# A change to a kernel

A Trainium2 kernel in raw Bass. Each change is traced through the code before it is run; then its result is given, and at the end why.

## The inputs

The reference program's inputs, by name, type and shape:

~~~text
L0_attn_x: float32 [16, 512, 256]
L0_attn_time_decay: float32 [256]
L0_attn_time_first: float32 [256]
L0_attn_time_mix_k: float32 [1, 1, 256]
L0_attn_time_mix_v: float32 [1, 1, 256]
L0_attn_time_mix_r: float32 [1, 1, 256]
L0_attn_Wk: float32 [256, 256]
L0_attn_Wv: float32 [256, 256]
L0_attn_Wr: float32 [256, 256]
L0_attn_Wo: float32 [256, 256]
L0_ffn_dw_kernel: float32 [256, 1, 3]
L0_ffn_dw_bias: float32 [256]
L0_ffn_pw_w: float32 [256, 256]
L0_ffn_pw_b: float32 [256]
L0_ffn_router_w: float32 [8, 256]
L0_ffn_router_b: float32 [8]
L0_ffn_expert_w: float32 [8, 256, 256]
L0_ffn_expert_b: float32 [8, 256]
L0_ffn_out_w: float32 [256, 256]
L0_ffn_out_b: float32 [256]
L0_ffn_norm_w: float32 [256]
L0_ffn_ff_down_w: float32 [64, 256]
L0_ffn_ff_down_b: float32 [64]
L0_ffn_ff_up_w: float32 [256, 64]
L0_ffn_ff_up_b: float32 [256]
~~~

## The kernel

This version passes the check below. Parts that the changes do not touch are left out, as marked.

~~~python
from contextlib import ExitStack
import concourse.bass as bass
from concourse import mybir
F32 = mybir.dt.float32
F16 = mybir.dt.float16
AX_X = mybir.AxisListType.X
ALU = mybir.AluOpType
ACT = mybir.ActivationFunctionType
P = 128
NEG_INF = -1e38
LN_EPS = 1e-5
RMS_EPS = 1e-6
WSCALE = 64.0
VECS = ["time_decay", "time_first", "mix_k", "mix_v", "mix_r", "conv0", "conv1", "conv2", "conv_b", "pw_b"]
class Signal:
    def __init__(self, sem, per):
        self.sem, self.per = sem, per
    def at(self, seq, n=None):
        return self.per * seq + (self.per if n is None else n)
    def rises(self, seq, n):
        value = self.at(seq, n)
        return not isinstance(value, int) or value > 0
def build(nc, x, vecs, w_attn, w_pw, w_router, w_expert, w_out, w_down, w_up, b_rows, b_down, norm_w, out):
    B, T, C = x.shape
    H = C // P
    NT = T // P
    NE = w_router.shape[1]
    HID = w_down.shape[1]
    NG = NE * C // T
    EPG = NE // NG
    RB, UB, OB = NE * C, NE * C + NE, NE * C + NE + C
    NROW = OB + C
    NV = len(VECS)
    with ExitStack() as ctx:
        def sb(name, shape, dt=F32):
            return ctx.enter_context(nc.sbuf_tensor(name, shape, dt))
        def ps(name, shape):
            return ctx.enter_context(nc.psum_tensor(name, shape, F32))
        def sig(name, per):
            return Signal(ctx.enter_context(nc.semaphore(name)), per)
# ... lines 41 to 52 left out
        wul = sb("wul", [HID + 2, C], F16)
        wrout = sb("wrout", [P, H, NE])
        wrh = sb("wrh", [P, H, NE], F16)
        wrl = sb("wrl", [P, H, NE], F16)
        weh = sb("weh", [P, H, NE * C], F16)
        wel = sb("wel", [P, H, NE * C], F16)
        BP = 8
        bias = sb("bias", [BP, NROW // BP])
# ... lines 61 to 67 left out
        ident16 = sb("ident16", [P, P], F16)
        rank = sb("rank", [P, NT, NE])
        minus_half = sb("minus_half", [P, NT])
        sqrt_c = sb("sqrt_c", [P, NT])
# ... lines 72 to 112 left out
        x1l = sb("x1l", [P, H, T], F16)
        lg = sb("lg", [P, NT, NE])
        lg2 = sb("lg2", [P, NT, NE])
        hit = sb("hit", [P, 2, NT, NE])
        top = sb("top", [P, 2, NT])
        first = sb("first", [P, 2, NT])
        gap = sb("gap", [P, NT])
        th = sb("th", [P, NT])
        w12 = sb("w12", [P, 2, NT])
        sel = sb("sel", [P, 2, NT, NE])
        rw = sb("rw", [P, NT, NE])
        NY = 8
        ye = sb("ye", [P, NY, T])
        wstage = ye[:].rearrange("p (h y) t -> p h (y t)", h=H)
        comb = sb("comb", [P, NT, C])
        combt = sb("combt", [P, H, T])
        sq = sb("sq", [P, C])
# ... lines 130 to 159 left out
        rstd1_ready = sig("rstd1_ready", 4)
        xn1_ready = sig("xn1_ready", NT)
        t1_done = sig("t1_done", 2)
        xt1_ready = sig("xt1_ready", 2)
        faded = [sig("faded_" + m, 2) for m in "kvr"]
        mixed = sig("mixed", 6)
        kvr_done = sig("kvr_done", 6)
        k_ready = sig("k_ready", 2)
        v_ready = sig("v_ready", 2)
        tr_ready = sig("tr_ready", 2)
        p_ready = sig("p_ready", 2)
        diffs = sig("diffs", 3)
        e1_ready = sig("e1_ready", 2)
        e2_ready = sig("e2_ready", 1)
        sg_ready = sig("sg_ready", 2)
        wkv = sig("wkv", 10)
        rwkv_ready = sig("rwkv_ready", 1)
        ln_ready = sig("ln_ready", 1)
        rec_ready = sig("rec_ready", 1)
        wo_done = sig("wo_done", 2)
        xres_in = sig("xres_in", 16)
        x2_ready = sig("x2_ready", 2)
        stats2 = sig("stats2", NT)
        moments2 = sig("moments2", 7)
        rstd2_ready = sig("rstd2_ready", 4)
        xn2_ready = sig("xn2_ready", NT)
        t2_done = sig("t2_done", 2)
        xt2_ready = sig("xt2_ready", 2)
        tap_ready = sig("tap_ready", 2)
        conv = sig("conv", 4)
        pw_done = sig("pw_done", 2)
        s1_ready = sig("s1_ready", 2)
        x1_ready = sig("x1_ready", 2)
        x1h_ready = sig("x1h_ready", 2)
        x1l_ready = sig("x1l_ready", 2)
        routed = sig("routed", 1)
        logits_read = sig("logits_read", 1)
        picks = sig("picks", 11)
        route = sig("route", 5)
        tanh_ready = sig("tanh_ready", 1)
        expert_done = sig("expert_done", NT * NG)
        ye_ready = sig("ye_ready", NT * NG)
        combined = sig("combined", NT * NE)
        t3_done = sig("t3_done", NT)
        combt_ready = sig("combt_ready", NT)
        moe_done = sig("moe_done", 2)
        ms_ready = sig("ms_ready", NT)
        rms_ready = sig("rms_ready", 6)
        h_ready = sig("h_ready", NT)
        xh_ready = sig("xh_ready", 1)
        x2t_ready = sig("x2t_ready", 1)
        t4_done = sig("t4_done", 2)
        ht_ready = sig("ht_ready", 2)
        down_done = sig("down_done", 1)
        ffg_ready = sig("ffg_ready", 1)
        ffh_ready = sig("ffh_ready", 2)
        ffl_ready = sig("ffl_ready", 1)
        up_done = sig("up_done", 2)
        y_ready = sig("y_ready", 2)
        stored = sig("stored", 16)
        x_tok = x.rearrange("b (t p) c -> b p t c", p=P)
        out_tok = out.rearrange("b (t p) c -> b p t c", p=P)
        WKV_AT = {3: 5, 5: 6, 7: 7, 8: 8, 10: 9}
        EARLY_CONST = 5
        BIAS_CONST = 6
        DVE_CONST = BIAS_CONST + 3
        def on(seq):
            return not isinstance(seq, int) or 0 <= seq < B
        def is_first(seq):
            return isinstance(seq, int) and seq == 0
        def dram_seq(ap, seq):
            return ap[bass.ds(seq, 1)].rearrange("a p t c -> p (a t) c")
        def schedule(eng, body, between={}):
            for g in range(-4, 1):
                body(g, g + 1, g + 2, g + 3, g + 4)
                if g in between:
                    between[g]()
            with eng.Fori(1, B - 5) as g:
                body(g, g + 1, g + 2, g + 3, g + 4)
            for g in range(B - 5, B):
                body(g, g + 1, g + 2, g + 3, g + 4)
        block = ctx.enter_context(nc.Block())
        @block.sync
        def _(sp):
            halves = lambda w: w.rearrange("(h p) c -> p h c", p=P)
            sp.dma_start(xa[:], dram_seq(x_tok, 0)).then_inc(x_in.sem, 16)
            sp.dma_start(vec[:], vecs).then_inc(vecs_in.sem, 16)
            for h in range(H):
                sp.dma_start(wstage[:, h], w_expert[h * P:(h + 1) * P, :]).then_inc(stage_in[h].sem, 16)
            sp.dma_start(wa[:], w_attn.rearrange("m (h p) c -> p m h c", p=P)).then_inc(attn_w_in.sem, 16)
            sp.dma_start(wpw[:], halves(w_pw)).then_inc(small_w_in.sem, 16)
            sp.dma_start(wrout[:], halves(w_router)).then_inc(small_w_in.sem, 16)
            sp.dma_start(wout[:], halves(w_out)).then_inc(small_w_in.sem, 16)
            for part in (slice(0, HID), slice(HID, 2 * HID)):
                sp.dma_start(wdown[:, :, part], halves(w_down)).then_inc(small_w_in.sem, 16)
                sp.dma_start(wup[part, :], w_up).then_inc(small_w_in.sem, 16)
                sp.dma_start(bdown[part, :], b_down).then_inc(small_w_in.sem, 16)
            sp.dma_start(normw[:], norm_w.to_broadcast([P, C])).then_inc(small_w_in.sem, 16)
            spread = lambda cols: cols.rearrange("a (p k) -> (a p) k", p=BP)
            sp.dma_start(bias[:, 0:OB // BP], spread(b_rows[:, 0:OB])).then_inc(bias_in.sem, 16)
            sp.dma_start(bias[:, OB // BP:], spread(b_rows[:, OB:])).then_inc(bias_in.sem, 16)
            def body(g, f, b, a, n):
                if on(n + 1):
                    if on(n):
                        sp.wait_ge(xn1_ready.sem, xn1_ready.at(n))
                    sp.dma_start(xa[:], dram_seq(x_tok, n + 1)).then_inc(x_in.sem, 16)
                if on(a):
                    if on(b):
                        sp.wait_ge(x2_ready.sem, x2_ready.at(b))
                    sp.dma_start(xres[:], dram_seq(x_tok, a)).then_inc(xres_in.sem, 16)
                if on(g):
                    sp.wait_ge(y_ready.sem, y_ready.at(g))
                    sp.dma_start(dram_seq(out_tok, g), yo[:]).then_inc(stored.sem, 16)
            def gather_biases():
                sp.wait_ge(dve_const.sem, BIAS_CONST)
                sp.wait_ge(pool_const.sem, pool_const.per)
                for row, part in ((0, bias_h), (1, bias_l)):
                    for c0, c1 in ((0, OB), (OB, NROW)):
                        sp.dma_start(brow[row:row + 1, c0:c1].rearrange("a (p k) -> a p k", p=BP),
                                     part[:, c0 // BP:c1 // BP]).then_inc(brow_in.sem, 16)
                sp.wait_ge(brow_in.sem, 16 * 4)
                sp.dma_start(wul[HID:HID + 2, :], brow[0:2, UB:UB + C]).then_inc(brow_in.sem, 16)
# ... lines 282 to 284 left out
        def _(pool):
# ... lines 286 to 296 left out
            nc.gpsimd.memset(brow[:], 0.0).then_inc(pool_const.sem, 1)
            for e in range(NE):
                ins = nc.gpsimd.memset(rank[:, :, e:e + 1], float(NE - e))
            ins.then_inc(pool_const.sem, 1)
            pool.wait_ge(pool_const.sem, pool_const.per - 2)
# ... lines 302 to 327 left out
            def inverse_rms(seq, i):
                t = slice(2 * i, 2 * i + 2)
                pool.wait_ge(ms_ready.sem, ms_ready.at(seq, 2 * i + 2))
                if on(seq - 1):
                    pool.wait_ge(rms_ready.sem, rms_ready.at(seq - 1))
                    pool.wait_ge(h_ready.sem, h_ready.at(seq - 1))
                nc.gpsimd.tensor_tensor(msv[:, t], ms[:, t], rms_eps_c[:, t], ALU.add).then_inc(rms_ready.sem, 1)
                pool.wait_ge(rms_ready.sem, rms_ready.at(seq, 3 * i + 1))
                nc.gpsimd.tensor_tensor(msp[:, t], msv[:, t], minus_half[:, t], ALU.pow).then_inc(rms_ready.sem, 1)
                pool.wait_ge(rms_ready.sem, rms_ready.at(seq, 3 * i + 2))
                nc.gpsimd.tensor_tensor(rms[:, t], msp[:, t], sqrt_c[:, t], ALU.mult).then_inc(rms_ready.sem, 1)
            def body(g, f, b, a, n):
                if on(g):
                    inverse_rms(g, 1)
                if on(n):
                    rstd(n, st1, mo1, pw1, rstd1, shift1, stats1, moments1, rstd1_ready, xn1_ready)
                if on(b):
                    rstd(b, st2, mo2, pw2, rstd2, shift2, stats2, moments2, rstd2_ready, xn2_ready)
                if on(f):
                    inverse_rms(f, 0)
            schedule(pool, body)
        @block.tensor
        def _(te):
            def transpose_all(src, done):
                for h in range(H):
                    for t in range(NT):
                        mm = nc.tensor.transpose(pt[:, h, t * P:(t + 1) * P], src[:, t, h * P:(h + 1) * P], ident[:])
                    mm.then_inc(done.sem, 1)
            def product(dst, weight, m, src, done):
                for h in range(H):
                    mm = nc.tensor.matmul(dst, weight[:, h, m * P:(m + 1) * P], src[:, h, :],
                                          start=h == 0, stop=h == H - 1)
                mm.then_inc(done.sem, 1)
            def body(g, f, b, a, n):
                draining = on(f) and not on(a)
                def experts(t, groups=range(NG)):
                    tok = slice(t * P, (t + 1) * P)
                    for grp in groups:
                        i = t * NG + grp
                        if ye_ready.rises(f, i - 1):
                            te.wait_ge(ye_ready.sem, ye_ready.at(f, i - 1))
                        dst, cols = pe[:, i % 2, :], slice(grp * T, (grp + 1) * T)
                        nc.tensor.matmul(dst, ones2[:], brow[:, cols], start=True, stop=False)
                        for h in range(H):
                            nc.tensor.matmul(dst, x1h[:, h, tok], weh[:, h, cols], start=False, stop=False)
                            nc.tensor.matmul(dst, x1h[:, h, tok], wel[:, h, cols], start=False, stop=False)
                            mm = nc.tensor.matmul(dst, x1l[:, h, tok], weh[:, h, cols], start=False, stop=h == H - 1)
                        mm.then_inc(expert_done.sem, 1)
                def turn_combined(seq, t):
                    te.wait_ge(combined.sem, combined.at(seq, NE * (t + 1)))
                    if t < 2:
                        if on(n):
                            te.wait_ge(xt1_ready.sem, xt1_ready.at(n, t + 1))
                        if on(g):
                            te.wait_ge(ffg_ready.sem, ffg_ready.at(g))
                        if t == 1 and on(b):
                            te.wait_ge(xt2_ready.sem, xt2_ready.at(b, 2))
                    else:
                        te.wait_ge(combt_ready.sem, combt_ready.at(seq, t - 1))
                        if on(seq + 1):
                            te.wait_ge(xt2_ready.sem, xt2_ready.at(seq + 1, t - 1))
                    for h in range(H):
                        mm = nc.tensor.transpose(pt[:, t % 2, h * P:(h + 1) * P], comb[:, t, h * P:(h + 1) * P],
                                                 ident[:])
                    mm.then_inc(t3_done.sem, 1)
                def mix_out(seq, i):
                    if on(seq + 1):
                        te.wait_ge(x2_ready.sem, x2_ready.at(seq + 1, i + 1))
                    if on(seq - 1):
                        te.wait_ge(y_ready.sem, y_ready.at(seq - 1, i + 1))
                    for t in range(2 * i, 2 * i + 2):
                        tok = slice(t * P, (t + 1) * P)
                        te.wait_ge(combt_ready.sem, combt_ready.at(seq, t + 1))
                        dst = po[:, i, t % 2, :]
                        nc.tensor.matmul(dst, ones2[:], brow[:, OB:OB + C], start=True, stop=False)
                        for h in range(H):
                            part = dst[:, h * P:(h + 1) * P]
                            nc.tensor.matmul(part, x1h[:, h, tok], ident16[:], start=False, stop=False)
                            nc.tensor.matmul(part, x1l[:, h, tok], ident16[:], start=False, stop=False)
                        for h in range(H):
                            mm = nc.tensor.matmul(dst, combt[:, h, tok], wout[:, h, :], start=False, stop=h == H - 1)
                    mm.then_inc(moe_done.sem, 1)
                def turn_front():
                    te.wait_ge(xn1_ready.sem, xn1_ready.at(n))
                    if on(g):
                        te.wait_ge(ffg_ready.sem, ffg_ready.at(g))
                    if on(a):
                        te.wait_ge(xt1_ready.sem, xt1_ready.at(a))
                    if on(f):
                        te.wait_ge(xt2_ready.sem, xt2_ready.at(f))
                    transpose_all(xn1, t1_done)
                def project():
                    te.wait_ge(rwkv_ready.sem, rwkv_ready.at(b))
                    for i in range(2):
                        if on(g):
                            te.wait_ge(h_ready.sem, h_ready.at(g, 2 * i + 2))
                        if on(f):
                            te.wait_ge(x2_ready.sem, x2_ready.at(f, i + 1))
                        for t in range(2 * i, 2 * i + 2):
                            for h in range(H):
                                mm = nc.tensor.matmul(po[:, i, t % 2, :], rwkv[:, h, t * P:(t + 1) * P], wo2[:, h, :],
                                                      start=h == 0, stop=h == H - 1)
                        mm.then_inc(wo_done.sem, 1)
                def turn_proj():
                    te.wait_ge(xn2_ready.sem, xn2_ready.at(b))
                    if on(f):
                        te.wait_ge(combt_ready.sem, combt_ready.at(f, 1))
                    if on(n):
                        te.wait_ge(xt1_ready.sem, xt1_ready.at(n))
                    transpose_all(xn2, t2_done)
                def pointwise(half):
                    te.wait_ge(conv.sem, conv.at(f))
                    if on(a):
                        te.wait_ge(tr_ready.sem, tr_ready.at(a, half + 1))
                    else:
                        te.wait_ge(logits_read.sem, logits_read.at(g))
                        if on(b):
                            te.wait_ge(tr_ready.sem, tr_ready.at(b, half + 1))
                    product(pk[:, half, :], wpw, half, cv, pw_done)
                def feed_up():
                    te.wait_ge(ffh_ready.sem, ffh_ready.at(g))
                    te.wait_ge(ffl_ready.sem, ffl_ready.at(g))
                    for i in range(2):
                        if on(b):
                            te.wait_ge(x2_ready.sem, x2_ready.at(b, i + 1))
                        for t in range(2 * i, 2 * i + 2):
                            dst = po[:, i, t % 2, :]
                            nc.tensor.matmul(dst, ffs[:, t * P:(t + 1) * P], wuh[:], start=True, stop=False)
                            mm = nc.tensor.matmul(dst, ffh[:, t * P:(t + 1) * P], wul[:], start=False, stop=True)
                        mm.then_inc(up_done.sem, 1)
# ... lines 458 to 478 left out
                if draining:
                    pointwise(1)
                if on(b) and not on(f):
                    project()
                if on(a):
                    te.wait_ge(mixed.sem, mixed.at(a))
                    for half in range(H):
                        te.wait_ge(v_ready.sem, v_ready.at(a, half + 1))
                        product(pk[:, half, :], wa[:, 2], half, xr, kvr_done)
                if on(f) and not draining:
                    pointwise(0)
                if on(g):
# ... lines 491 to 496 left out
                    transpose_all(hh, t4_done)
                if on(f) and not draining:
                    pointwise(1)
                if on(g):
# ... lines 501 to 504 left out
                    mm.then_inc(down_done.sem, 1)
                if on(b) and on(f):
                    project()
                if on(f):
# ... lines 509 to 516 left out
                    for t in range(NT):
                        tok = slice(t * P, (t + 1) * P)
                        dst = pk[:, 0, t * NE:(t + 1) * NE]
                        nc.tensor.matmul(dst, ones2[:], brow[:, RB:RB + NE], start=True, stop=False)
                        for h in range(H):
                            nc.tensor.matmul(dst, x1h[:, h, tok], wrh[:, h, :], start=False, stop=False)
# ... lines 523 to 544 left out
            def for_attention():
                te.wait_ge(attn_w_in.sem, 16)
            def for_projection():
                te.wait_ge(dve_const.sem, 1)
            def for_pointwise():
                te.wait_ge(small_w_in.sem, small_w_in.per)
            te.wait_ge(pool_const.sem, pool_const.per)
            te.wait_ge(early_const.sem, EARLY_CONST)
            schedule(te, body, {-4: for_attention, -3: for_projection, -2: for_pointwise})
        @block.scalar
        def _(act):
            act.wait_ge(vecs_in.sem, 16)
            act.activation(decay[:], vec[:, 0, :], ACT.Exp).then_inc(decay_exp.sem, 1)
            act.wait_ge(early_const.sem, EARLY_CONST)
            def body(g, f, b, a, n):
                draining = on(f) and not on(a)
                def fade(m, h):
                    act.wait_ge(xt1_ready.sem, xt1_ready.at(n, h + 1))
                    if on(a):
                        act.wait_ge(kvr_done.sem, kvr_done.at(a, H * (m + 1)))
                    act.activation((xk, xv, xr)[m][:, h, :], xt1[:, h, 0:T], ACT.Identity,
                                   scale=keep[:, m, h:h + 1]).then_inc(faded[m].sem, 1)
                def pointwise_silu(h):
                    act.wait_ge(pw_done.sem, pw_done.at(f, h + 1))
                    if on(g):
                        act.wait_ge(x1l_ready.sem, x1l_ready.at(g))
                    act.activation(x1[:, h, :], pk[:, h, :], ACT.Silu, bias=vec[:, 9, h:h + 1]).then_inc(s1_ready.sem, 1)
                def normalise(seq, src, rs, shift, dst, rstd_ready, ready, turned, tiles):
                    act.wait_ge(rstd_ready.sem, rstd_ready.at(seq))
                    if on(seq - 1):
                        act.wait_ge(turned.sem, turned.at(seq - 1))
                    for t in tiles:
                        act.activation(dst[:, t, :], src[:, t, :], ACT.Identity, scale=rs[:, t:t + 1],
                                       bias=shift[:, t:t + 1]).then_inc(ready.sem, 1)
                def normalise_front(tiles):
                    normalise(n, xa, rstd1, shift1, xn1, rstd1_ready, xn1_ready, t1_done, tiles)
                def normalise_proj(tiles):
                    normalise(b, x2, rstd2, shift2, xn2, rstd2_ready, xn2_ready, t2_done, tiles)
                def silus(t, groups):
                    for grp in groups:
                        i = t * NG + grp
                        act.wait_ge(expert_done.sem, expert_done.at(f, i + 1))
                        if combined.rises(f, EPG * (i + 1 - NY)):
                            act.wait_ge(combined.sem, combined.at(f, EPG * (i + 1 - NY)))
                        act.activation(ye[:, i % NY, :], pe[:, i % 2, :], ACT.Silu,
                                       scale=1.0 / WSCALE).then_inc(ye_ready.sem, 1)
                def copy_combined(seq, t):
                    act.wait_ge(t3_done.sem, t3_done.at(seq, t + 1))
                    if on(seq - 1):
                        act.wait_ge(moe_done.sem, moe_done.at(seq - 1))
                    act.copy(combt[:, :, t * P:(t + 1) * P],
                             pt[:, t % 2, 0:C].rearrange("p (h k) -> p h k", h=H)).then_inc(combt_ready.sem, 1)
                def squares(seq, i):
                    act.wait_ge(moe_done.sem, moe_done.at(seq, i + 1))
                    if on(seq - 1):
                        act.wait_ge(rms_ready.sem, rms_ready.at(seq - 1))
                    for t in range(2 * i, 2 * i + 2):
                        if ms_ready.rises(seq, t):
                            act.wait_ge(ms_ready.sem, ms_ready.at(seq, t))
                        act.activation(sq[:], po[:, i, t % 2, :], ACT.Square,
                                       accum_out=ms[:, t:t + 1]).then_inc(ms_ready.sem, 1)
                def reciprocal():
                    act.wait_ge(wkv.sem, wkv.at(b, 6))
                    act.activation(den[:], den[:], ACT.Ln, bias=one[:, 0:1]).then_inc(ln_ready.sem, 1)
                    act.wait_ge(ln_ready.sem, ln_ready.at(b))
                    act.activation(den[:], den[:], ACT.Exp, scale=-1.0).then_inc(rec_ready.sem, 1)
                def copy_k():
                    for h in range(H):
                        act.wait_ge(kvr_done.sem, kvr_done.at(a, h + 1))
                        if on(b):
                            act.wait_ge(diffs.sem, diffs.at(b))
                        act.copy(kk[:, h, :], pk[:, h, :]).then_inc(k_ready.sem, 1)
                def copy_v():
                    for h in range(H):
                        act.wait_ge(kvr_done.sem, kvr_done.at(a, H + h + 1))
                        if on(b):
                            act.wait_ge(wkv.sem, wkv.at(b))
                        act.copy(vv[:, h, :], pk[:, h, :]).then_inc(v_ready.sem, 1)
                def exponentials():
                    act.wait_ge(diffs.sem, diffs.at(a, 1))
                    for h in range(H):
                        act.activation(fd[:, h, :], fd[:, h, :], ACT.Exp, bias=decay[:, h:h + 1]).then_inc(e1_ready.sem, 1)
                    act.wait_ge(diffs.sem, diffs.at(a, 2))
                    act.activation(gd[:], gd[:], ACT.Exp).then_inc(e2_ready.sem, 1)
                def tanh_r():
                    for h in range(H):
                        act.wait_ge(kvr_done.sem, kvr_done.at(a, 2 * H + h + 1))
                        if on(b):
                            act.wait_ge(wkv.sem, wkv.at(b))
                        act.activation(tr[:, h, :], pk[:, h, :], ACT.Tanh, scale=0.5).then_inc(tr_ready.sem, 1)
                def sigma():
                    act.wait_ge(diffs.sem, diffs.at(a, 3))
                    for h in range(H):
                        act.activation(sd[:, h, :], sd[:, h, :], ACT.Sigmoid, bias=neg_first[:, h:h + 1],
                                       scale=-1.0).then_inc(sg_ready.sem, 1)
                def copy_front():
                    for h in range(H):
                        act.wait_ge(t1_done.sem, t1_done.at(n, h + 1))
                        if on(a):
                            act.wait_ge(mixed.sem, mixed.at(a))
                        act.copy(xt1[:, h, 1:1 + T], pt[:, h, :]).then_inc(xt1_ready.sem, 1)
                def copy_proj():
                    for h in range(H):
                        act.wait_ge(t2_done.sem, t2_done.at(b, h + 1))
                        if on(f):
                            act.wait_ge(x1_ready.sem, x1_ready.at(f, h + 1))
                        act.copy(xt2[:, h, 2:2 + T], pt[:, h, :]).then_inc(xt2_ready.sem, 1)
                def first_tap():
                    for h in range(H):
                        act.wait_ge(xt2_ready.sem, xt2_ready.at(b, h + 1))
                        if on(f):
                            act.wait_ge(pw_done.sem, pw_done.at(f))
                        act.activation(cv[:, h, :], xt2[:, h, 2:2 + T], ACT.Identity, bias=vec[:, 8, h:h + 1],
                                       scale=vec[:, 7, h:h + 1]).then_inc(tap_ready.sem, 1)
                if on(n) and not on(f):
                    if on(a):
                        act.preload_act_table_set("natural_log_exp_and_others")
# ... lines 662 to 679 left out
                    for m in (1, 2):
                        for h in range(H):
                            fade(m, h)
                    return
                if (on(b) or on(a)) and not draining:
                    act.preload_act_table_set("natural_log_exp_and_others")
                if on(a):
                    copy_k()
                if on(g):
                    copy_combined(g, 2)
                if on(b) and not draining:
                    reciprocal()
                if draining:
# ... lines 693 to 711 left out
                        act.wait_ge(t4_done.sem, t4_done.at(g, h + 1))
                        if on(g - 1):
                            act.wait_ge(down_done.sem, down_done.at(g - 1))
                        act.copy(ht[:, h, :], pt[:, h, :]).then_inc(ht_ready.sem, 1)
                if on(a):
                    sigma()
                if on(f) and not draining:
                    act.preload_act_table_set("silu_and_others")
                if on(f):
                    if not draining:
                        pointwise_silu(0)
                        pointwise_silu(1)
                    for h in range(H):
                        act.wait_ge(x1_ready.sem, x1_ready.at(f, h + 1))
                        if on(g):
                            act.wait_ge(moe_done.sem, moe_done.at(g))
                        act.copy(x1h[:, h, :], x1[:, h, :]).then_inc(x1h_ready.sem, 1)
                if on(g):
                    act.preload_act_table_set("gelu_and_others")
                    act.wait_ge(down_done.sem, down_done.at(g))
                    if on(g - 1):
                        act.wait_ge(ffl_ready.sem, ffl_ready.at(g - 1))
                        act.wait_ge(up_done.sem, up_done.at(g - 1))
                    act.activation(ffg[:], pt[:, 0, :], ACT.Gelu, bias=bdown[:, 0:1]).then_inc(ffg_ready.sem, 1)
                    act.wait_ge(ffg_ready.sem, ffg_ready.at(g))
                    act.copy(ffs[:], ffg[:]).then_inc(ffh_ready.sem, 1)
                    act.copy(ffh[0:HID, :], ffg[0:HID, :]).then_inc(ffh_ready.sem, 1)
                if on(f):
                    act.wait_ge(x2_ready.sem, x2_ready.at(f))
                    if on(g):
                        act.wait_ge(xh_ready.sem, xh_ready.at(g))
                    act.copy(x2t[:], x2[:]).then_inc(x2t_ready.sem, 1)
                    act.preload_act_table_set("silu_and_others")
                    silus(0, (0, 1))
                    act.wait_ge(route.sem, route.at(f, 1))
                    if on(g):
                        act.wait_ge(route.sem, route.at(g))
                    act.activation(th[:], gap[:], ACT.Tanh, scale=0.5 / WSCALE).then_inc(tanh_ready.sem, 1)
                    for i in range(2, 6):
                        silus(i // NG, (i % NG,))
                        if on(n):
                            normalise_front((i - 2,))
                    silus(1, (2,))
                if on(n):
                    copy_front()
                if on(f):
                    silus(1, (3,))
                    if on(n):
                        fade(0, 0)
                    copy_combined(f, 0)
                    silus(2, (0,))
                    if on(n):
                        fade(0, 1)
                    for i in range(1, NG + 1):
                        silus(2 + i // NG, (i % NG,))
                        if on(b):
                            normalise_proj((i - 1,))
                    silus(3, (1,))
                if on(b):
                    copy_proj()
                if on(f):
                    if on(n):
                        fade(2, 0)
                    silus(3, (2,))
                    copy_combined(f, 1)
                if on(b):
                    first_tap()
                if on(f):
                    if on(n):
                        fade(1, 0)
                        fade(1, 1)
                        fade(2, 1)
                    silus(3, (3,))
                    squares(f, 0)
            def for_feed_forward():
                act.wait_ge(small_w_in.sem, small_w_in.per)
            schedule(act, body, {-2: for_feed_forward})
        @block.vector
        def _(dve):
            v = nc.vector
            dve.wait_ge(vecs_in.sem, 16)
            v.tensor_scalar(neg_first[:], vec[:, 1, :], -1.0, None, ALU.mult).then_inc(early_const.sem, 1)
            v.memset(one[:], 1.0).then_inc(early_const.sem, 1)
            v.tensor_scalar(keep[:], vec[:, 2:5, :], -1.0, 1.0, ALU.mult, ALU.add).then_inc(early_const.sem, 1)
            for h in range(H):
                v.memset(xt1[:, h, 0:1], 0.0)
                v.memset(xt2[:, h, 0:2], 0.0)
                v.memset(pp[:, h, 0:1], NEG_INF)
                v.memset(aa[:, h, 0:1], 0.0)
                ins = v.memset(bb[:, h, 0:1], 0.0)
            ins.then_inc(early_const.sem, 1)
            dve.wait_ge(decay_exp.sem, 1)
            v.tensor_scalar(decay[:], decay[:], -1.0, None, ALU.mult).then_inc(early_const.sem, 1)
            def constants():
                dve.wait_ge(attn_w_in.sem, 16)
                v.tensor_scalar(wo2[:], wa[:, 3], 0.5, None, ALU.mult).then_inc(dve_const.sem, 1)
                dve.wait_ge(bias_in.sem, bias_in.per)
                v.tensor_scalar(bias[:, 0:OB // BP], bias[:, 0:OB // BP], WSCALE, None, ALU.mult).then_inc(dve_const.sem, 1)
                dve.wait_ge(small_w_in.sem, small_w_in.per)
                v.tensor_scalar(wrh[:], wrout[:], WSCALE, None, ALU.mult).then_inc(dve_const.sem, 1)
# ... lines 812 to 824 left out
            def expert_parts():
                for h in range(H):
                    dve.wait_ge(stage_in[h].sem, stage_in[h].per)
                    v.tensor_scalar(weh[:, h, :], wstage[:, h], WSCALE, None, ALU.mult).then_inc(weh_ready.sem, 1)
                    dve.wait_ge(weh_ready.sem, h + 1)
                    v.scalar_tensor_tensor(out=wel[:, h, :], in0=wstage[:, h], scalar=WSCALE, in1=weh[:, h, :],
                                           op0=ALU.mult, op1=ALU.subtract).then_inc(wel_ready.sem, 1)
            def body(g, f, b, a, n):
                def wkv_step(i):
                    if i == 0:
                        dve.wait_ge(e2_ready.sem, e2_ready.at(a))
                        dve.wait_ge(v_ready.sem, v_ready.at(a))
                        v.tensor_tensor(ev[:], gd[:], vv[:], ALU.mult).then_inc(wkv.sem, 1)
                    elif i in (1, 2):
                        h = i - 1
                        dve.wait_ge(e1_ready.sem, e1_ready.at(a, h + 1))
                        dve.wait_ge(wkv.sem, wkv.at(a, 1))
                        v.tensor_tensor_scan(aa[:, h, 1:1 + T], fd[:, h, :], ev[:, h, :], 0.0, ALU.mult,
                                             ALU.add).then_inc(wkv.sem, 1)
                    elif i in (3, 4):
                        h = i - 3
                        v.tensor_tensor_scan(bb[:, h, 1:1 + T], fd[:, h, :], gd[:, h, :], 0.0, ALU.mult,
                                             ALU.add).then_inc(wkv.sem, 1)
                    elif i == 5:
                        dve.wait_ge(sg_ready.sem, sg_ready.at(a))
                        dve.wait_ge(wkv.sem, wkv.at(a, 5))
                        if on(b):
                            dve.wait_ge(rwkv_ready.sem, rwkv_ready.at(b))
                        v.scalar_tensor_tensor(out=den[:], in0=bb[:, :, 0:T], scalar=1.0, in1=sd[:],
                                               op0=ALU.subtract, op1=ALU.mult).then_inc(wkv.sem, 1)
                    elif i == 6:
                        v.tensor_tensor(num[:], aa[:, :, 0:T], vv[:], ALU.subtract).then_inc(wkv.sem, 1)
                    elif i == 7:
                        dve.wait_ge(wkv.sem, wkv.at(a, 7))
                        v.tensor_tensor(num[:], num[:], sd[:], ALU.mult).then_inc(wkv.sem, 1)
                    elif i == 8:
                        dve.wait_ge(wkv.sem, wkv.at(a, 8))
                        v.tensor_tensor(num[:], num[:], vv[:], ALU.add).then_inc(wkv.sem, 1)
                    elif i == 9:
                        dve.wait_ge(wkv.sem, wkv.at(a, 9))
                        dve.wait_ge(tr_ready.sem, tr_ready.at(a))
                        v.scalar_tensor_tensor(out=num[:], in0=tr[:], scalar=1.0, in1=num[:], op0=ALU.add,
                                               op1=ALU.mult).then_inc(wkv.sem, 1)
                def residual(i):
                    dve.wait_ge(xres_in.sem, xres_in.at(b))
                    if on(f):
                        dve.wait_ge(xn2_ready.sem, xn2_ready.at(f))
                        dve.wait_ge(x2t_ready.sem, x2t_ready.at(f))
                    dve.wait_ge(wo_done.sem, wo_done.at(b, i + 1))
                    t = slice(2 * i, 2 * i + 2)
                    v.tensor_tensor(x2[:, t, :], po[:, i], xres[:, t, :], ALU.add).then_inc(x2_ready.sem, 1)
                def stats_proj():
                    dve.wait_ge(x2_ready.sem, x2_ready.at(b))
                    if on(f):
                        dve.wait_ge(rstd2_ready.sem, rstd2_ready.at(f))
                    for t in range(NT):
                        v.bn_stats(st2[:, t, :], x2[:, t, :]).then_inc(stats2.sem, 1)
                def convolve(seq):
                    for tap in (1, 2):
                        for h in range(H):
                            dve.wait_ge(tap_ready.sem, tap_ready.at(seq, h + 1))
                            if tap == 2:
                                dve.wait_ge(conv.sem, conv.at(seq, h + 1))
                            v.scalar_tensor_tensor(out=cv[:, h, :], in0=xt2[:, h, 2 - tap:2 - tap + T],
                                                   scalar=vec[:, 7 - tap, h:h + 1], in1=cv[:, h, :],
                                                   op0=ALU.mult, op1=ALU.add).then_inc(conv.sem, 1)
                def mix(seq, m, dst):
                    for h in range(H):
                        dve.wait_ge(faded[m].sem, faded[m].at(seq, h + 1))
                        v.scalar_tensor_tensor(out=dst[:, h, :], in0=xt1[:, h, 1:1 + T], scalar=vec[:, 2 + m, h:h + 1],
                                               in1=dst[:, h, :], op0=ALU.mult, op1=ALU.add).then_inc(mixed.sem, 1)
                def last_sum():
                    dve.wait_ge(xh_ready.sem, xh_ready.at(g))
                    if on(g - 1):
                        dve.wait_ge(stored.sem, stored.at(g - 1))
                    for i in range(2):
                        dve.wait_ge(up_done.sem, up_done.at(g, i + 1))
                        t = slice(2 * i, 2 * i + 2)
                        v.scalar_tensor_tensor(out=yo[:, t, :], in0=po[:, i], scalar=1.0 / WSCALE, in1=xh[:, t, :],
                                               op0=ALU.mult, op1=ALU.add).then_inc(y_ready.sem, 1)
                def stats_front():
                    dve.wait_ge(x_in.sem, x_in.at(n))
                    if on(a):
                        dve.wait_ge(rstd1_ready.sem, rstd1_ready.at(a))
                    for t in range(NT):
                        v.bn_stats(st1[:, t, :], xa[:, t, :]).then_inc(stats1.sem, 1)
                def quotient():
                    dve.wait_ge(rec_ready.sem, rec_ready.at(b))
                    dve.wait_ge(wkv.sem, wkv.at(b))
                    if on(f):
                        dve.wait_ge(wo_done.sem, wo_done.at(f))
                    v.tensor_tensor(rwkv[:], num[:], den[:], ALU.mult).then_inc(rwkv_ready.sem, 1)
                def scale_h(i):
                    dve.wait_ge(rms_ready.sem, rms_ready.at(g, 3 * i + 3))
                    if on(g - 1):
                        dve.wait_ge(t4_done.sem, t4_done.at(g - 1))
                        dve.wait_ge(xh_ready.sem, xh_ready.at(g - 1))
                    for t in range(2 * i, 2 * i + 2):
                        v.scalar_tensor_tensor(out=hh[:, t, :], in0=po[:, i, t % 2, :], scalar=rms[:, t:t + 1],
                                               in1=normw[:], op0=ALU.mult, op1=ALU.mult).then_inc(h_ready.sem, 1)
                def running_maximum():
                    if on(b):
                        dve.wait_ge(diffs.sem, diffs.at(b))
                    for h in range(H):
                        dve.wait_ge(k_ready.sem, k_ready.at(a, h + 1))
                        v.tensor_tensor_scan(pp[:, h, 1:1 + T], decay[:, h:h + 1].to_broadcast([P, T]), kk[:, h, :],
                                             NEG_INF, ALU.add, ALU.max).then_inc(p_ready.sem, 1)
                def differences():
                    dve.wait_ge(p_ready.sem, p_ready.at(a))
                    if on(b):
                        dve.wait_ge(wkv.sem, wkv.at(b))
                    v.tensor_tensor(fd[:], pp[:, :, 0:T], pp[:, :, 1:1 + T], ALU.subtract).then_inc(diffs.sem, 1)
                    v.tensor_tensor(gd[:], kk[:], pp[:, :, 1:1 + T], ALU.subtract).then_inc(diffs.sem, 1)
                def difference_sd():
                    v.tensor_tensor(sd[:], kk[:], pp[:, :, 0:T], ALU.subtract).then_inc(diffs.sem, 1)
                if on(n) and not on(f):
                    if on(b):
                        quotient()
# ... lines 943 to 961 left out
                    mix(n, 1, xv)
                    return
                if on(a):
                    running_maximum()
                    differences()
                    mix(a, 2, xr)
                if on(g):
                    scale_h(0)
                if on(f) and on(a) and not is_first(f):
                    convolve(f)
                if on(g):
# ... lines 973 to 998 left out
                if on(f):
                    wide = lambda x: x.unsqueeze(2).to_broadcast([P, NT, NE])
                    def largest(j, src):
                        v.tensor_reduce(top[:, j], src[:], AX_X, ALU.max).then_inc(picks.sem, 1)
                    def ranked(j, src):
                        dve.wait_ge(picks.sem, picks.at(f, 6 * j + 1))
                        v.tensor_tensor(hit[:, j], src[:], wide(top[:, j]), ALU.is_equal).then_inc(picks.sem, 1)
                        dve.wait_ge(picks.sem, picks.at(f, 6 * j + 2))
                        v.tensor_tensor(hit[:, j], hit[:, j], rank[:], ALU.mult).then_inc(picks.sem, 1)
                    def first_of(j):
                        dve.wait_ge(picks.sem, picks.at(f, 6 * j + 3))
                        v.tensor_reduce(first[:, j], hit[:, j], AX_X, ALU.max).then_inc(picks.sem, 1)
                    def select(j):
                        dve.wait_ge(picks.sem, picks.at(f, 6 * j + 4))
                        v.tensor_tensor(sel[:, j], rank[:], wide(first[:, j]), ALU.is_equal).then_inc(picks.sem, 1)
                    dve.wait_ge(routed.sem, routed.at(f))
                    if on(g):
                        dve.wait_ge(route.sem, route.at(g))
                    v.tensor_copy(lg[:], pk[:, 0, 0:NT * NE].rearrange("p (t e) -> p t e", e=NE)).then_inc(logits_read.sem, 1)
                if on(a):
                    wkv_step(2)
                if on(f):
                    dve.wait_ge(logits_read.sem, logits_read.at(f))
                    largest(0, lg)
                if on(a):
                    wkv_step(3)
                if on(f):
                    ranked(0, lg)
                if on(g):
                    dve.wait_ge(ffh_ready.sem, ffh_ready.at(g, 1))
                    v.tensor_tensor(ffs[HID:], ffg[HID:], ffs[HID:], ALU.subtract).then_inc(ffl_ready.sem, 1)
                if on(f):
                    first_of(0)
                if on(b):
                    residual(0)
                if on(f):
                    select(0)
                if on(b):
                    residual(1)
                if on(f):
                    dve.wait_ge(picks.sem, picks.at(f, 5))
                    v.scalar_tensor_tensor(out=lg2[:], in0=sel[:, 0], scalar=NEG_INF, in1=lg[:], op0=ALU.mult,
                                           op1=ALU.add).then_inc(picks.sem, 1)
                if on(a):
                    wkv_step(4)
                if on(f):
                    dve.wait_ge(picks.sem, picks.at(f, 6))
                    largest(1, lg2)
                    dve.wait_ge(picks.sem, picks.at(f, 7))
                    v.tensor_tensor(gap[:], top[:, 0], top[:, 1], ALU.subtract).then_inc(route.sem, 1)
                    ranked(1, lg2)
                    first_of(1)
                    select(1)
                if on(f):
                    dve.wait_ge(tanh_ready.sem, tanh_ready.at(f))
                    if on(g):
                        dve.wait_ge(combined.sem, combined.at(g))
                    for j, s in ((0, 0.5), (1, -0.5)):
                        v.tensor_scalar(w12[:, j, :], th[:], s, 0.5, ALU.mult, ALU.add).then_inc(route.sem, 1)
                    dve.wait_ge(picks.sem, picks.at(f))
                    dve.wait_ge(route.sem, route.at(f, 3))
                    v.tensor_tensor(sel[:], sel[:], w12[:].unsqueeze(3).to_broadcast([P, 2, NT, NE]),
                                    ALU.mult).then_inc(route.sem, 1)
                    dve.wait_ge(route.sem, route.at(f, 4))
                    v.tensor_tensor(rw[:], sel[:, 0], sel[:, 1], ALU.add).then_inc(route.sem, 1)
                    dve.wait_ge(route.sem, route.at(f, 5))
                    for t in range(NT):
                        for grp in range(NG):
                            i = t * NG + grp
                            dve.wait_ge(ye_ready.sem, ye_ready.at(f, i + 1))
                            for k in range(EPG):
                                e = grp * EPG + k
                                src = ye[:, i % NY, k * C:(k + 1) * C]
                                if e == 0:
                                    if on(g):
                                        dve.wait_ge(t3_done.sem, t3_done.at(g, t + 1))
                                    v.tensor_scalar(comb[:, t, :], src, rw[:, t, 0:1], None,
                                                    ALU.mult).then_inc(combined.sem, 1)
                                else:
                                    dve.wait_ge(combined.sem, combined.at(f, t * NE + e))
                                    v.scalar_tensor_tensor(out=comb[:, t, :], in0=src, scalar=rw[:, t, e:e + 1],
                                                           in1=comb[:, t, :], op0=ALU.mult,
                                                           op1=ALU.add).then_inc(combined.sem, 1)
                            if on(a) and i in WKV_AT:
                                wkv_step(WKV_AT[i])
                            if on(b) and i == 1:
                                stats_proj()
                            if on(b) and not on(n) and i == 14:
                                convolve(b)
                            if on(g) and i == 4:
                                last_sum()
                            if on(n) and i == 12:
                                mix(n, 0, xk)
                            if on(n) and i == 14:
                                mix(n, 1, xv)
                else:
                    last_sum()
            schedule(dve, body, {-4: constants})
def kernel(**inputs):
    import numpy as np
    import concourse.bacc as bacc
    from concourse.bass_utils import run_bass_kernel_spmd
    g = {k: np.asarray(v) for k, v in inputs.items()}
    C = g["L0_attn_x"].shape[2]
    conv = g["L0_ffn_dw_kernel"]
    vectors = [g["L0_attn_time_decay"], g["L0_attn_time_first"], g["L0_attn_time_mix_k"].reshape(C),
               g["L0_attn_time_mix_v"].reshape(C), g["L0_attn_time_mix_r"].reshape(C), conv[:, 0, 0], conv[:, 0, 1],
               conv[:, 0, 2], g["L0_ffn_dw_bias"], g["L0_ffn_pw_b"]]
    arrays = {
        "in_x": g["L0_attn_x"],
        "in_vecs": np.stack([v.reshape(C // P, P).T for v in vectors], axis=1),
        "in_w_attn": np.stack([g["L0_attn_" + n].T for n in ("Wk", "Wv", "Wr", "Wo")]),
        "in_w_pw": g["L0_ffn_pw_w"].T,
        "in_w_router": g["L0_ffn_router_w"].T,
        "in_w_expert": g["L0_ffn_expert_w"].transpose(2, 0, 1).reshape(C, -1),
        "in_w_out": g["L0_ffn_out_w"].T,
        "in_w_down": g["L0_ffn_ff_down_w"].T,
        "in_w_up": g["L0_ffn_ff_up_w"].T,
        "in_b_rows": np.concatenate([g["L0_ffn_expert_b"].reshape(-1), g["L0_ffn_router_b"],
                                     g["L0_ffn_ff_up_b"], g["L0_ffn_out_b"]])[None, :],
        "in_b_down": g["L0_ffn_ff_down_b"][:, None],
        "in_norm_w": g["L0_ffn_norm_w"][None, :],
# ... lines 1121 to 1123 left out
    args = [nc.dram_tensor(k, v.shape, mybir.dt.from_np(v.dtype), kind="ExternalInput").ap() for k, v in arrays.items()]
    shape = g["L0_attn_x"].shape
    out = nc.dram_tensor("out_y", shape, F32, kind="ExternalOutput").ap()
    build(nc, *args, out)
    r = run_bass_kernel_spmd(nc, [arrays], core_ids=[0])
    return r.results[0]["out_y"]
~~~

## The check

Each version is built for the chip and then run in the instruction-level simulator with its race detector on. The run must end, and the outputs must be finite and agree with the reference within bounds. A version can fail by a data race, a semaphore race, a deadlock, NaN or inf, wrong values, a read of memory that it has not written, or a refusal by the build. The simulator fills memory that was never written with NaN and refuses most reads of bytes that still belong to an earlier tile.

## Change 1, to the kernel above

~~~diff
--- before.py
+++ after.py
@@ -199,7 +199,8 @@
         tanh_ready = sig("tanh_ready", 1)
         expert_done = sig("expert_done", NT * NG)
         ye_ready = sig("ye_ready", NT * NG)
-        combined = sig("combined", NT * NE)
+        combined = sig("combined", NT * (NE - 1) + 1)
+        comb_begun = sig("comb_begun", NT - 1)
         t3_done = sig("t3_done", NT)
         combt_ready = sig("combt_ready", NT)
         moe_done = sig("moe_done", 2)
@@ -223,6 +224,8 @@
         EARLY_CONST = 5
         BIAS_CONST = 6
         DVE_CONST = BIAS_CONST + 3
+        def sums(t, n):
+            return t * (NE - 1) + n + 1
         def on(seq):
             return not isinstance(seq, int) or 0 <= seq < B
         def is_first(seq):
@@ -374,7 +377,7 @@
                             mm = nc.tensor.matmul(dst, x1l[:, h, tok], weh[:, h, cols], start=False, stop=h == H - 1)
                         mm.then_inc(expert_done.sem, 1)
                 def turn_combined(seq, t):
-                    te.wait_ge(combined.sem, combined.at(seq, NE * (t + 1)))
+                    te.wait_ge(combined.sem, combined.at(seq, sums(t, NE - 1)))
                     if t < 2:
                         if on(n):
                             te.wait_ge(xt1_ready.sem, xt1_ready.at(n, t + 1))
@@ -584,10 +587,20 @@
                     for grp in groups:
                         i = t * NG + grp
                         act.wait_ge(expert_done.sem, expert_done.at(f, i + 1))
-                        if combined.rises(f, EPG * (i + 1 - NY)):
-                            act.wait_ge(combined.sem, combined.at(f, EPG * (i + 1 - NY)))
+                        if i >= NY:
+                            old_t, old_grp = (i - NY) // NG, (i - NY) % NG
+                            act.wait_ge(combined.sem, combined.at(f, sums(old_t, EPG * old_grp + EPG - 1)))
+                        elif on(g):
+                            act.wait_ge(combined.sem, combined.at(g))
                         act.activation(ye[:, i % NY, :], pe[:, i % 2, :], ACT.Silu,
                                        scale=1.0 / WSCALE).then_inc(ye_ready.sem, 1)
+                def begin_combined(t):
+                    act.wait_ge(route.sem, route.at(f))
+                    act.wait_ge(ye_ready.sem, ye_ready.at(f, t * NG + 1))
+                    if on(g):
+                        act.wait_ge(t3_done.sem, t3_done.at(g, t + 1))
+                    act.activation(comb[:, t, :], ye[:, t * NG % NY, 0:C], ACT.Identity,
+                                   scale=rw[:, t, 0:1]).then_inc(comb_begun.sem, 1)
                 def copy_combined(seq, t):
                     act.wait_ge(t3_done.sem, t3_done.at(seq, t + 1))
                     if on(seq - 1):
@@ -751,6 +764,7 @@
                         silus(i // NG, (i % NG,))
                         if on(n):
                             normalise_front((i - 2,))
+                    begin_combined(1)
                     silus(1, (2,))
                 if on(n):
                     copy_front()
@@ -764,8 +778,11 @@
                         fade(0, 1)
                     for i in range(1, NG + 1):
                         silus(2 + i // NG, (i % NG,))
+                        if i == 1:
+                            begin_combined(2)
                         if on(b):
                             normalise_proj((i - 1,))
+                    begin_combined(3)
                     silus(3, (1,))
                 if on(b):
                     copy_proj()
@@ -1053,6 +1070,7 @@
                     dve.wait_ge(tanh_ready.sem, tanh_ready.at(f))
                     if on(g):
                         dve.wait_ge(combined.sem, combined.at(g))
+                        dve.wait_ge(comb_begun.sem, comb_begun.at(g))
                     for j, s in ((0, 0.5), (1, -0.5)):
                         v.tensor_scalar(w12[:, j, :], th[:], s, 0.5, ALU.mult, ALU.add).then_inc(route.sem, 1)
                     dve.wait_ge(picks.sem, picks.at(f))
@@ -1069,13 +1087,16 @@
                             for k in range(EPG):
                                 e = grp * EPG + k
                                 src = ye[:, i % NY, k * C:(k + 1) * C]
-                                if e == 0:
+                                if e == 0 and t > 0:
+                                    dve.wait_ge(comb_begun.sem, comb_begun.at(f, t))
+                                elif e == 0:
                                     if on(g):
                                         dve.wait_ge(t3_done.sem, t3_done.at(g, t + 1))
                                     v.tensor_scalar(comb[:, t, :], src, rw[:, t, 0:1], None,
                                                     ALU.mult).then_inc(combined.sem, 1)
                                 else:
-                                    dve.wait_ge(combined.sem, combined.at(f, t * NE + e))
+                                    if t == 0 or e > 1:
+                                        dve.wait_ge(combined.sem, combined.at(f, sums(t, e - 1)))
                                     v.scalar_tensor_tensor(out=comb[:, t, :], in0=src, scalar=rw[:, t, e:e + 1],
                                                            in1=comb[:, t, :], op0=ALU.mult,
                                                            op1=ALU.add).then_inc(combined.sem, 1)
~~~

### Trace

1. The hunks, in order.
   - `combined` goes from NT*NE to NT*(NE-1)+1 per sequence, and semaphore `comb_begun` (NT-1) is new.
   - Helper `sums(t, n)` is added.
   - The PE wait in `turn_combined` is re-indexed.
   - The `silus` guard on `ye` slots is rewritten. `begin_combined(t)` is new on ScalarE: it reads `ye` and `rw`, writes `comb[:, t]`, and increments `comb_begun`.
   - Calls for t=1, 2, 3 are placed in the ScalarE body.
   - VectorE gains a wait on `comb_begun.at(g)` before the routing weights.
   - The VectorE sum loop skips e=0 for t>0 and re-indexes its waits.

2. Sizes. `WKV_AT`, `i == 14`, and the four `pt`/`po` tiles fit NT=4, NG=4, NE=8, EPG=2, C=256, T=512, H=2. `combined.per` is then 4*7+1 = 29 and `comb_begun.per` is 3. VectorE increments 8 times for t=0 and 7 times for each of t=1, 2, 3, so 29. ScalarE makes three calls, so 3. Both totals match.

3. Does `sums` name the right increment? For t=0, e=0 it gives 1, and e=7 gives 8. For t=1 the first VectorE sum is e=1, the ninth increment; sums(1,1) = 7+1+1 = 9. For t=2, e=1 it gives 16, and the count after t=1 is 15. For t=3, e=7 it gives 29. `turn_combined` waits at 8, 15, 22 and 29, each the last sum of its tile. The counts agree.

4. The VectorE chain for `comb[:, t]`. At t=0, e=1 the wait is sums(0,0)=1, the `tensor_scalar`. At t=1, e=0 the queue waits `comb_begun.at(f, 1)` and issues nothing. Then e=1 has no `combined` wait, but its in1 was written by ScalarE, and the wait just before covers that write. At e=2 the wait is sums(1,1)=9. At t=3, e=7 it is sums(3,6)=28. Each read-modify-write has a completion wait in front of it, which matters because the Trainium skill's Vector engine page says the pipeline drain does not make a same-engine read-after-write safe.

5. Does `begin_combined` read the right slot? `t * NG % NY` gives 4, 0, 4 for t=1, 2, 3, the slots of i=4, 8, 12, with columns 0:C for e=0. The wait `ye_ready.at(f, t * NG + 1)` gives 5, 9, 13. Before begin_combined(1) the loop over 2..5 has issued i=4 and i=5. Before begin_combined(2), i=8 and i=9 are issued. Before begin_combined(3), the trip i=4 has called `silus(3, (0,))`, which is 12. No call waits for a Silu queued behind it, and slot 4 has not been overwritten at either read.

6. Is `rw` ready, and can it be overwritten early? `route.at(f)` is 5f+5, the increment of the `rw` add. In the next sequence VectorE waits `comb_begun.at(g)` before `w12`, `sel` and `rw` are written, so all three ScalarE reads are complete. That closes the new write-after-read.

7. Overwriting of `ye`. For i=8 the wait is sums(0,1)=2, after e=0 and e=1 of slot 0. For i=12 it is sums(1,1)=9; that increment belongs to an instruction issued after VectorE waited for `comb_begun.at(f, 1)`, so ScalarE's read of slot 4 is also ordered before it. For i=15 it is sums(1,7)=15. For i<8 with `on(g)`, `combined.at(g)` covers every old VectorE read, and through the `comb_begun` waits the ScalarE reads. For f=0 no wait is issued; the old expression gave at most 0 for i<8, so `rises` was false as well. The `wstage` alias is therefore guarded by the path from `wel_ready` to PE, whose wait is not in the printed lines; the change removes nothing there.

8. Overwriting of `comb[:, t]`. The `t3_done.at(g, t + 1)` wait left VectorE for t>0 and now stands in `begin_combined`. PE reached that increment only after `combined.at(g, sums(t, 7))`, so the older sums are complete too. VectorE's e=1 write follows the ScalarE write. t=0 keeps its own wait. Whether left-out lines alias `comb` is not visible; its printed declaration is a separate `sb`.

9. Could the stronger wait `combined.at(g)` lock up before `silus(0, ...)`? Earlier in the same body ScalarE waits `moe_done.at(g)` for `x1h`. That needs all four `combt_ready` of g, hence all of `combined` for g. The new wait is already satisfied there.

10. Could `route.at(f)` in begin_combined(1) close a cycle? VectorE reaches the `rw` add after `tanh_ready`, `x2t_ready`, `ffh_ready` and `wo_done`, which ScalarE or PE supply earlier. PE's `project` precedes the experts in the printed order. `stats_proj`, `last_sum` and the later mixes come after `route`. The new `comb_begun.at(g)` wait needs only calls of the previous body. No loop forms.

11. VectorE at t=1 needs begin_combined(1), which precedes `copy_front` and `copy_combined(f, 0)`. At t=2 it needs begin_combined(2), behind i=9, whose wait is sums(0,3)=4, and behind `copy_combined(f, 0)`, which needs only t=0 sums. At t=3 it needs begin_combined(3), behind four `normalise_proj` calls that depend on `stats_proj` at i=1, and behind i=12, which needs count 9. VectorE can supply each before it stops. The t3_done waits for g need 2, 3, 4, all covered by `moe_done.at(g)`. This holds in the draining trips as well, since the calls depend only on `on(f)`.

12. Legality. The ScalarE instruction takes SBUF fp32 in and out with a [P,1] fp32 scale, the form `normalise` uses. It needs Identity; the Trainium skill's activation page says cheap functions such as identity are in every set, so the silu set serves. `comb_begun` has one incrementing engine, whose queue is strict FIFO, so no other increment can meet a wait. The product rw*ye is fp32 on either engine.

13. Weighing. No fault was found. The riskiest new access is ScalarE's read of `rw` and slot 4 for t=1 against their reuse; `comb_begun.at(g)` closes the first and the wait at sums(1,1) closes the second. What remains uncertain is the left-out text. The forecast is a pass.

Verdict before the run: it passes the check (chance of passing: 90 in 100).

### Result

The version passed the check. It also gave the right result on a Trainium2 chip.

## Why change 1 passed

A near version failed with a data race:

~~~text
RaceCondition: Single-core race (core 0)
READ(comb) without proper synchronization with prior op WRITE(comb) which is DVE instruction #137, but this READ is only synchronized with DVE instructions through #136.
Prior Instruction I-4794 : DVE TensorScalarPtr wait:S[ye_ready]>=1 out=[dt.float32@comb_set:[[1024, 128], [1, 256]]] in=[dt.float32@ye_set:[[4096, 128], [1, 256]], dt.float32@rw_set:[[32, 128], [1, 1]]] op0=AluOpType.mult reverse0=False op1=AluOpType.bypass reverse1=False apply_transpose=False is_tensor_scalar_addr=False is_scalar_tensor_tensor=False is_tensor_tensor_scan=False negate_second_output=False  update:S[combined]++1
[cut]
~~~

From that version to this one:

~~~diff
--- before.py
+++ after.py
@@ -226,5 +226,5 @@
         DVE_CONST = BIAS_CONST + 3
         def sums(t, n):
-            return t * (NE - 1) + n + (1 if t == 0 and n > 0 else 0) + (1 if t > 0 else 0)
+            return t * (NE - 1) + n + 1
         def on(seq):
             return not isinstance(seq, int) or 0 <= seq < B
~~~

For t = 0 the `comb` chain stays on VectorE. At e == 0 `v.tensor_scalar(comb[:, t, :], ...)` makes the first `combined` increment. At e == 1 the read-modify-write takes `comb` as in1 behind `dve.wait_ge(combined.sem, combined.at(f, sums(t, e - 1)))`. The kept line `return t * (NE - 1) + n + 1` gives sums(0, 0) = 1, so that wait needs the producer's completion.

The near version's expression differs at one point only: sums(0, 0) = 0. For n > 0 at t = 0 it also gives n + 1, and for t > 0 it also gives 7t + n + 1. At e == 1 the wait for sequence 0 was therefore for 0, which asks for nothing. The message names that producer: a DVE TensorScalarPtr with op0 mult that writes `comb`, waits `ye_ready` >= 1 and increments `combined`. It says the read of `comb` was synchronised one DVE instruction short, through #136 instead of #137. The reader's instruction is cut off; it is likely the e == 1 sum at t = 0.

The deciding rule is in the Trainium skill's Vector engine page: the drain between two Vector instructions does not make a read-after-write safe. The passing version also gave the right result on the chip; the near version on a chip is not run.

The trace in hindsight. Steps 3 and 4 decided it: sums(0,0)=1, "the `tensor_scalar`", with a completion wait before every sum. That is exactly the value the near version lost.

Step 6 has one false detail: "before `w12`, `sel` and `rw` are written". `select(0)` and `select(1)` write `sel` before the `comb_begun.at(g)` wait; only its later multiply follows. ScalarE reads `rw`, not `sel`, so the closure stands.

Step 7's `wstage` guard, the `comb` alias in step 8, and the order of PE's experts in steps 10 and 11 rest on left-out lines. The pass settles these for the tested run. Step 13's named risk, `rw` and slot 4, was closed correctly, but the near version failed at t = 0 instead.

To carry over. When a helper replaces per-step semaphore targets in a VectorE accumulation chain, evaluate it at the first index and check that the first read-modify-write waits for a count that includes its producer's increment.
